# Reordered input loads on the sync queue, four lead rows for the dense edge windows, and all message ReLUs moved to ScalarE

A Trainium2 kernel in raw Bass, reviewed for correctness before it was run.

## The reference

~~~python
import numpy as np
import jax
import jax.numpy as jnp
def _softmax(x, axis=-1):
    return jax.nn.softmax(x, axis=axis)
def _gelu(x):
    return jax.nn.gelu(x, approximate=True)
def _silu(x):
    return jax.nn.silu(x)
def _sigmoid(x):
    return jax.nn.sigmoid(x)
def _layernorm(x, axis=-1, eps=1e-05):
    m = jnp.mean(x, axis=axis, keepdims=True)
    v = jnp.var(x, axis=axis, keepdims=True)
    return (x - m) / jnp.sqrt(v + eps)
def _scatter_add(tgt, idx, src, axis=0):
    return tgt.at[idx].add(src)
def _segment_sum(src, seg, n):
    return jax.ops.segment_sum(src, seg, n)
kernel_name = 'mk_gnn_preln_d1_gnn_r8_93fdd7'
def setup_inputs(seed: int=0):
    np.random.seed(seed)
    _w = jnp.asarray
    def _rec_inputs():
        import jax
        import jax.numpy as jnp
        _gk = jax.random.key(seed)
        x = -0.000202 + 1 * jax.random.normal(jax.random.fold_in(_gk, 1), (6250, 128), jnp.float32)
        _s = jax.random.randint(jax.random.fold_in(_gk, 2), (100000,), 0, 6250, jnp.int32)
        _d = jax.random.randint(jax.random.fold_in(_gk, 3), (100000,), 0, 6250, jnp.int32)
        _loop = jnp.arange(6250, dtype=jnp.int32)
        src = jnp.concatenate([_s, _d, _loop])
        dst = jnp.concatenate([_d, _s, _loop])
        _o = jnp.argsort(dst, stable=True)
        src = src[_o]
        dst = dst[_o]
        edge_type_3 = jax.random.randint(jax.random.fold_in(_gk, 12), (206250,), 0, 3, jnp.int32)
        node_type_3 = jax.random.randint(jax.random.fold_in(_gk, 13), (6250,), 0, 3, jnp.int32)
        return (x, src, dst, edge_type_3, node_type_3)
    x, src, dst, edge_type_3, node_type_3 = _rec_inputs()
    def _L0_gnn_setup():
        import jax, jax.numpy as jnp
        import numpy as np
        N_NODES = 6250
        N_EDGES = 100000
        D = 128
        T = 3
        NODE_IN = D + T * D
        key = jax.random.key(seed)
        ks = jax.random.split(key, 8)
        scale = 0.05
        return {'node_feature': jax.random.normal(ks[0], (N_NODES, D), jnp.float32), 'W_e': jax.random.normal(ks[1], (T, D, D), jnp.float32) * scale, 'b_e': jnp.zeros((T, D), jnp.float32), 'W_n': jax.random.normal(ks[2], (T, D, NODE_IN), jnp.float32) * scale, 'b_n': jnp.zeros((T, D), jnp.float32), 'edge_src': jax.random.randint(ks[3], (N_EDGES,), 0, N_NODES, jnp.int32), 'edge_dst': jax.random.randint(ks[4], (N_EDGES,), 0, N_NODES, jnp.int32), 'edge_type': jax.random.randint(ks[5], (N_EDGES,), 0, T, jnp.int32), 'node_type': jax.random.randint(ks[6], (N_NODES,), 0, T, jnp.int32)}
    _L0_gnn_all = _L0_gnn_setup()
    _L0_gnn_in = {k: v for k, v in _L0_gnn_all.items() if k in ('W_e', 'b_e', 'W_n', 'b_n')}
    del _L0_gnn_all
    return {'x': x, 'src': src, 'dst': dst, 'edge_type_3': edge_type_3, 'node_type_3': node_type_3, 'L0_gnn_W_e': _L0_gnn_in['W_e'], 'L0_gnn_b_e': _L0_gnn_in['b_e'], 'L0_gnn_W_n': _L0_gnn_in['W_n'], 'L0_gnn_b_n': _L0_gnn_in['b_n']}
def reference(x, src, dst, edge_type_3, node_type_3, L0_gnn_W_e, L0_gnn_b_e, L0_gnn_W_n, L0_gnn_b_n):
    import jax
    import jax.numpy as jnp
    def _L0_gnn_ref(node_feature, W_e, b_e, W_n, b_n, edge_src, edge_dst, edge_type, node_type):
        import jax, jax.numpy as jnp
        import numpy as np
        N_NODES = 6250
        N_EDGES = 100000
        D = 128
        T = 3
        NODE_IN = D + T * D
        N, Din = node_feature.shape
        n_types = W_e.shape[0]
        out_dim = W_e.shape[1]
        src = node_feature[edge_src]
        parts = [jax.nn.relu(node_feature)]
        for t in range(n_types):
            msg = jax.nn.relu(src @ W_e[t].T + b_e[t])
            msg = jnp.where((edge_type == t)[:, None], msg, jnp.zeros((), msg.dtype))
            parts.append(jax.ops.segment_sum(msg, edge_dst, num_segments=N))
        agg = jnp.concatenate(parts, axis=1)
        updated = jnp.zeros((N, out_dim), node_feature.dtype)
        for t in range(n_types):
            o = agg @ W_n[t].T + b_n[t]
            updated = jnp.where((node_type == t)[:, None], o, updated)
        return updated + node_feature
    h = jnp.maximum(_layernorm(x, axis=-1), 0.0)
    x = x + _L0_gnn_ref(h, L0_gnn_W_e, L0_gnn_b_e, L0_gnn_W_n, L0_gnn_b_n, src, dst, edge_type_3, node_type_3)
    return x
_drawn_inputs = setup_inputs
def setup_inputs(seed=0):
    import zlib
    import numpy as np
    out = dict(_drawn_inputs(seed))
    spreads = {'L0_gnn_b_e': (0.0, 0.1), 'L0_gnn_b_n': (0.0, 0.1)}
    factors = {}
    for name, (base, spread) in spreads.items():
        noise = np.random.default_rng([zlib.crc32(name.encode()), seed]).standard_normal(out[name].shape)
        drawn = base * np.exp(spread * noise) if base else spread * noise
        out[name] = jnp.asarray(drawn.astype(out[name].dtype))
    for name, factor in factors.items():
        out[name] = (out[name] * factor).astype(out[name].dtype)
    return out
~~~

## The kernel before

This version passed the check below.

Parts that the change does not touch are left out, as marked.

~~~python
import concourse.bass as bass
from concourse import mybir
from contextlib import ExitStack
F32 = mybir.dt.float32
I32 = mybir.dt.int32
BF16 = mybir.dt.bfloat16
F16 = mybir.dt.float16
ALU = mybir.AluOpType
ACT = mybir.ActivationFunctionType
AX_X = mybir.AxisListType.X
P = 128
T = 3
EPS = 1e-5
TPG = 4
GE = TPG * P
UN = 4
HN = 8
CHUNKS = (8, 24)
DEVIATE = (7, 18)
FAR = 1 << 20
PAD_SRC = 2666666
PAD_TYPE = -T * PAD_SRC
BATCHES = 22
BW = 2
WT = 15
WE = WT * P
SLOTS = 6
OFF = (0, 3, 9, 11)
WID = (8, 8, 7, 9)
WS = 9
MID = 9
WG = 20
D_OFF = (0, 4, 8, 12, 16, 20, 24, 29, 32, 35, 39, 43, 47, 51, 55)
D_WID = (9, 9, 8, 8, 8, 7, 7, 6, 7, 8, 8, 8, 8, 8, 9)
D_WS = 9
D_MID = 29
D_AT = 7
SL = 64
CUT = (0, 10, 20, 29, 39, 47, 55, 64)
UNITS = ((0, 1), (2, 3), (4, 5, 6))
OWN = ((0, 1, 2, 3), (5, 6, 7, 8), (10, 11, 12, 13, 14))
CROSS = (4, 9)
BG = BW * len(UNITS)
HALF = 64
LEFT = 32
HB = 49
HOTS = 3
WIDE = 8
WAKE = 10
MC = 7
SLOPE = 15.5
SLACK = 64
AHEAD = 72
def build(nc, x, src, dst, etype, ntype, w_e, b_e, w_n, b_n, out):
    N, D = x.shape
    E = src.shape[0]
    NB = -(-N // P)
    NF = N // P
    NR = N - NF * P
    NR16 = NR // 16 * 16
    G = -(-E // GE)
    GF = E // GE
    ER = E - GF * GE
    TD = T * D
    NW = BATCHES * BW
    E0 = E - NW * WE
    GD = -(-E0 // GE)
    NS = GD
    SF = E0 // GE
    SR = E0 - SF * GE
    PIECES = len(CUT) - 1
    NQ = T * BATCHES
    NA = LEFT + NB * P + SL
    NP = D // P + T
    SB_ = 2
    GB = SB_ + 1
    ES = SB_ * GE
    WC = (WT + 1) // 2
    EW = ES + WC * P
    JT = HB * D_WS
    COUNT = (P, GD - P)
    assert D == P and NR and ER and GF == G - 1 and NB == MC * 7 and NB == HB
    assert SF == GD - 1 and SR and NW <= HALF and BW * SL <= 128 and max(D_WID) == D_WS and WT % 2 == 1
    assert HB * max(z - a for a, z in zip(CUT, CUT[1:])) <= 512 and CUT[-1] == SL
    assert 5 * EW <= T * NA and EW % 4 == 0 and OFF[-1] + WS == WG and D_OFF[-1] + D_WS == SL and T * JT < 2048
    assert LEFT >= D_MID and SLOPE * G * 1.0 <= N and P < GD <= 2 * P
    table = nc.dram_tensor("message_table", [NB * P, TD], F32, kind="Internal").ap()
    table_rows = table.rearrange("n (t d) -> (n t) d", t=T)
    kept_planes = nc.dram_tensor("kept_planes", [(T - 1) * MC, P, MC * 3 * D], BF16, kind="Internal").ap()
    own_hT = nc.dram_tensor("own_hT", [NB, D, P], F32, kind="Internal").ap()
    D0, D1 = 1, NS - 4
    def group_at(s):
        return NS - 1 - s
    DENSE = [("build", k) for k in range(BG)]
# ... lines 95 to 99 left out
    EARLY = BG
    SIZE = {"prod": 3, "finish": 9}
    BUILD_SIZE = (2, 2, 3)
    def size(piece):
        kind, i = piece
        return BUILD_SIZE[i % 3] if kind == "build" else SIZE[kind]
    def dealt(finishing):
        steps = range(D0, D1 + 1)
# ... lines 108 to 135 left out
    HAND = dealt([])
    for _ in range(6):
        HAND = dealt([f + 1 for f in plan(HAND)[4]])
    PROD_STEP, LAST, READY, ORDER, FIN = plan(HAND)
    def pieces(s):
        return HAND.get(s, [])
    LATE = [j for j in range(NB) if FIN[j] > LAST[NQ - 2] + 2]
    SECOND = LATE[1::2]
    def bank_last(j):
        return max([k for k in range(j) if (k in SECOND) == (j in SECOND)], default=None)
    STEPS = FIN[-1] + 3
    ADD_S, ADD_D, THROUGH = [], [], []
# ... lines 148 to 165 left out
    SPLIT = (-1, -1, -1, 0, 0, 0, 2)
# ... lines 167 to 172 left out
    KEEP = [kept_step(k) for k in range((T - 1) * MC)]
    FETCH = [PROD_STEP[((k // MC + 1) * BATCHES - 1) * MC + k % MC] for k in range((T - 1) * MC)]
# ... lines 175 to 178 left out
    with ExitStack() as ctx:
        def sb(name, shape, dt=F32):
            return ctx.enter_context(nc.sbuf_tensor(name, shape, dt))
        def sem(name):
            return ctx.enter_context(nc.semaphore(name))
# ... lines 184 to 189 left out
        def prep(a, k):
            return a[:, k * EW:(k + 1) * EW]
        def near(a):
            return a[:, 0:ES].rearrange("p (b j) -> p b j", b=SB_)
        def far(a):
            return a[:, ES:EW]
        e_src, e_dst, e_typ = (prep(flat, k).bitcast(I32) for k in range(3))
# ... lines 197 to 199 left out
        FW = EW - ES
# ... lines 201 to 203 left out
        AB = HB * BW * SL
        KEPT = [u for own in OWN for u in own]
        JW = HB * sum(D_WID[u] for u in KEPT)
        JAT = {u: HB * sum(D_WID[v] for v in KEPT if v < u) for u in KEPT}
        JB = max(AB, NB * D)
# ... lines 209 to 271 left out
        xr = sb("xr", [P, 4, D])
        slots = sb("slots", [BW * SL, 2, D])
        ps = [ctx.enter_context(nc.psum_tensor(f"ps{i}", [P, 512], F32)) for i in range(8)]
        psT = ps[0:2]
        psH = [ps[2], ps[3], ps[6], ps[7]]
        psE = ps[4:6]
        psS = ps[0]
        psI = ps[1]
# ... lines 280 to 282 left out
        def sums_bank(j):
            return psQ[(NQ - 2) % 2] if j in SECOND else psF
        edges_in = sem("edges_in")
        x_in = [sem(f"x_in{i}") for i in range(3)]
        we_in = sem("we_in")
        wn_in = sem("wn_in")
        bias_in = sem("bias_in")
        small_in = sem("small_in")
        zeroed = sem("zeroed")
        consts = sem("consts")
        windows = sem("windows")
        ident_ok = sem("ident_ok")
        types_ok = sem("types_ok")
        bias_ok = sem("bias_ok")
        pads = sem("pads")
        xpad = sem("xpad")
        dv = sem("dv")
        w_t = sem("w_t")
        w_c = sem("w_c")
        stat = sem("stat")
        var_ok = sem("var_ok")
# ... lines 304 to 318 left out
        hT_ok = sem("hT_ok")
        tab_mm = sem("tab_mm")
        tab_msg = [sem(f"tab_msg{i}") for i in range(UN)]
        tab_out = [sem(f"tab_out{i}") for i in range(UN)]
# ... lines 323 to 369 left out
        fb_one = arena[:, TD:TD + TPG * TD].rearrange("p (u w) -> p u w", u=TPG)
        fb_key = [arena[:, 5 * TD + k * TPG:5 * TD + (k + 1) * TPG] for k in range(2)]
        fb_raw = arena[:, 5 * TD + 4 * TPG:5 * TD + 7 * TPG].bitcast(I32).rearrange("p (a u) -> p a u", a=3)
        fb_idx = arena[:, 5 * TD + 3 * TPG:5 * TD + 4 * TPG].bitcast(I32)
        fb_stage = arena[:, 6 * TD:7 * TD].rearrange("p (t d) -> p t d", t=T)
        ROWS_OUT = [16 * len(range(s, NB, UN)) for s in range(UN)]
        SETS = "AAAAAADDDADADDA"
        IDX, LOW, KEY, PAIR, OK, TYP = 4, 6, 7, 9, 13, 14
        TURN_AT = (22, 24, 26, 28, 30, 32, 34, 36, 41, 42, 44, 45, 46)
        SHARED = 35
        ZEROES = -(-(T * NA - 5 * EW) // GE)
        EDGE_LOADS = 3 * 6 + 2
        CUTS = (0,) + CHUNKS + (NB,)
        def blk(i):
            return slice(i * D, (i + 1) * D)
        def act_has(i):
            return i % 2 == 0 or i < SHARED
        def wide_keys(to, m):
            n = 2 * TPG
            b = (m - PAIR) // 2
            return (to[:, :, b * n:(b + 1) * n].rearrange("p w (c h) -> p c h w", h=2),
                    psE[m % 2][:, :].rearrange("p (c h w) -> p c h w", h=2, w=HALF)[:, :, :, 0:NW])
        def bank_of(i, p):
            return i // 3 * PIECES + p
        def set_sem(m):
            e = SETS[m]
            return turn_a if e == "A" else turn_d, SETS[:m + 1].count(e)
        block = ctx.enter_context(nc.Block())
        @block.sync
        def _(sp):
            for c in range(3):
                a, b = CUTS[c], min(CUTS[c + 1], NF)
                sp.dma_start(xb[:, a * D:b * D],
                             x[a * P:b * P, :].rearrange("(b p) d -> p b d", p=P)).then_inc(x_in[c], 16)
            sp.wait_ge(xpad, 1)
            sp.dma_start(xb[0:NR16, NF * D:NB * D], x[NF * P:NF * P + NR16, :]).then_inc(x_in[2], 16)
            sp.dma_start(xb[NR16:NR, NF * D:NB * D], x[NF * P + NR16:N, :]).then_inc(x_in[2], 16)
            def load_edges(k):
                wide = [e0[E0:E].rearrange("(w x) -> w x", x=WE) for e0 in (dst, src, etype)]
                if k >= 18:
                    h = (k - 18) * HALF
                    sp.dma_start(e_aux[h:h + NW, :].rearrange("w (a j) -> w a j", a=2),
                                 wide[0].rearrange("w (u j) -> w u j", j=P)[:, 0:D_AT + 1:D_AT, :]).then_inc(edges_in, 16)
                    return
                a, b = k // 6, k % 6
                to, e0 = ((e_dst, dst), (e_src, src), (e_typ, etype))[a]
                pairs = wide[a][:, 0:(WT - 1) * P].rearrange("w (c h j) -> w c h j", h=2, j=P)
                here = far(to).rearrange("p (c j) -> p c j", j=P)
                if b == 0:
                    sp.dma_start(near(to)[0:P, 0, :], e0[0:P * GE]
                                 .rearrange("(r j) -> r j", j=GE)).then_inc(edges_in, 16)
                elif b == 1:
                    sp.dma_start(near(to)[0:SF - P, 1, :], e0[P * GE:SF * GE]
                                 .rearrange("(r j) -> r j", j=GE)).then_inc(edges_in, 16)
                elif b == 2:
                    sp.dma_start(near(to)[SF - P:GD - P, 1, 0:SR], e0[SF * GE:E0]
                                 .rearrange("(r j) -> r j", r=1)).then_inc(edges_in, 16)
                elif b < 5:
                    h = b - 3
                    sp.dma_start(here[h * HALF:h * HALF + NW, 0:WC - 1, :], pairs[:, :, h, :]).then_inc(edges_in, 16)
                else:
                    sp.dma_start(here[0:NW, WC - 1, :], wide[a][:, (WT - 1) * P:WE]).then_inc(edges_in, 16)
            sp.wait_ge(pads, 3)
            for i in range(NB):
                sp.wait_ge(hT_ok, i + 1)
                sp.dma_start(own_hT[i, :, :], hT[:, i % HN, :]).then_inc(hT_out[i % HN], 16)
                sp.wait_ge(tab_msg[i % UN], i // UN + 1)
                sp.dma_start(table[i * P:(i + 1) * P, :], msg[:, i % UN, :]).then_inc(tab_out[i % UN], 16)
                for k in range(i, min(i + 1, EDGE_LOADS)):
                    load_edges(k)
            for s in range(HN):
                sp.wait_ge(hT_out[s], 16 * len(range(s, NB, HN)))
            for s in range(UN):
                sp.wait_ge(tab_out[s], ROWS_OUT[s])
            def load_planes(m):
                if m >= 3:
                    sp.wait_ge(m_low, m - 2)
                sp.dma_start(st[m % 3][:, :, :], table[m * MC * P:(m + 1) * MC * P, 0:D]
                             .rearrange("(h p) d -> p h d", p=P)).then_inc(m_in[m % 3], 16)
            def load_raw(k):
                t, c = k // MC + 1, k % MC
                if k == 0:
                    sp.wait_ge(m_low, MC)
                else:
                    sp.wait_ge(k_low, k)
                sp.dma_start(raw[:, :, :], table[c * MC * P:(c + 1) * MC * P, t * D:(t + 1) * D]
# ... lines 456 to 499 left out
        def _(pool):
            pool.iota(iota_p, [[1, P]], base=0, channel_multiplier=0,
                      allow_small_or_imprecise_dtypes=True).then_inc(consts, 1)
            pool.iota(iota_c[:, :], [[0, 1]], base=0, channel_multiplier=1,
                      allow_small_or_imprecise_dtypes=True).then_inc(consts, 1)
            pool.memset(xb[:, NF * D:NB * D], 0.0).then_inc(xpad, 1)
            pool.memset(e_src[:, GE:EW], PAD_SRC).then_inc(pads, 1)
            pool.memset(e_typ[:, GE:EW], PAD_TYPE).then_inc(pads, 1)
            pool.memset(e_aux, FAR)
            pool.memset(e_dst[:, GE:EW], FAR).then_inc(pads, 1)
            pool.iota(bound[:, 0:SB_], [[4 * P, SB_]], base=0, channel_multiplier=4,
                      allow_small_or_imprecise_dtypes=True).then_inc(consts, 1)
            pool.iota(bound[:, SB_:GB], [[0, 1]], base=E0 // P, channel_multiplier=WT,
                      allow_small_or_imprecise_dtypes=True).then_inc(consts, 1)
            pool.iota(iota_j[:, :], [[1, HB * D_WS]], base=1, channel_multiplier=0,
                      allow_small_or_imprecise_dtypes=True).then_inc(consts, 1)
            pool.iota(iota_l[:, :], [[1, P]], base=1, channel_multiplier=0,
                      allow_small_or_imprecise_dtypes=True).then_inc(consts, 1)
            for k in range(ZEROES):
                pool.wait_ge(h_ok, CHUNKS[0] + k + 1)
                a = 5 * EW + k * GE
                pool.memset(flat[:, a:min(a + GE, T * NA)], 0.0).then_inc(acc_zero, 1)
            for done, array in enumerate((1, 0, 3, 2, 4)):
                pool.wait_ge(edge_done, done + 1)
                for k in range(4):
                    a = array * EW + k * EW // 4
                    pool.memset(flat[:, a:a + EW // 4], 0.0).then_inc(acc_zero, 1)
            pool.wait_ge(turn_a, IDX + SB_)
            for s in range(UN):
                pool.wait_ge(tab_out[s], ROWS_OUT[s])
            for s in range(NS):
                if s >= SLOTS:
                    pool.wait_ge(grp_mm, s - (SLOTS - 1))
                for u in range(TPG):
                    pool.indirect_dma_start(
                        out=rows[:, s % SLOTS, u, :], out_offset=None, in_=table_rows,
                        in_offset=bass.IndirectOffsetOnAxis(ap=idx[:, group_at(s), u:u + 1], axis=0),
                    ).then_inc(landed[s % SLOTS], 16)
            pool.wait_ge(ctl_ok, 1)
            rest = pool.value_load(flag[0:1, 0:1], min_val=0, max_val=1)
            with pool.If(rest > 0):
                pool.wait_ge(d_prod, NQ * MC)
                pool.wait_ge(grp_mm, NS)
                pool.wait_ge(d_build, NQ * BW * PIECES)
                pool.iota(fb_iw, [[1, TD]], base=1, channel_multiplier=0,
                          allow_small_or_imprecise_dtypes=True).then_inc(fb_iota, 1)
# ... lines 546 to 556 left out
        def _(pe):
            n = [0]
            def weight(a):
# ... lines 560 to 562 left out
                n[0] += 1
            pe.wait_ge(consts, 6)
            for k in range(WAKE):
                pe.matmul(psE[k % 2][:, 0:HB * WIDE], iota_l[:, :], iota_j[:, 0:HB * WIDE], start=True, stop=True)
# ... lines 567 to 570 left out
            def tr(i):
                pe.wait_ge(h_ok, i + 1)
                pe.transpose(psT[i % 2][:, 0:P], h[:, i % UN, :], ident[:, :]).then_inc(h_t, 1)
            def mm(i):
                s = i % UN
                if i >= UN:
                    pe.wait_ge(tab_msg[s], i // UN)
                if i == 0:
                    pe.wait_ge(hT_ok, 1)
                    pe.matmul(psH[s][:, 0:TD], hT[:, i % HN, :], weT[:, :], start=True, stop=False)
                    pe.wait_ge(bias_ok, 1)
                    pe.matmul(psH[s][:, 0:TD], ones[:, :], be_all[:, :], start=False, stop=True).then_inc(tab_mm, 1)
                    return
                pe.matmul(psH[s][:, 0:TD], ones[:, :], be_all[:, :], start=True, stop=False)
                pe.wait_ge(hT_ok, i + 1)
                pe.matmul(psH[s][:, 0:TD], hT[:, i % HN, :], weT[:, :], start=False, stop=True).then_inc(tab_mm, 1)
            def turn(m, n, cols):
                if m >= 2:
# ... lines 589 to 631 left out
            for k in range(UN):
                pe.wait_ge(tab_msg[k], len(range(k, NB, UN)))
            pe.wait_ge(*set_sem(OK))
            pe.wait_ge(*set_sem(TYP))
# ... lines 636 to 665 left out
            def product(i):
                q, c = divmod(i, MC)
                if c == 0:
                    pe.wait_ge(d_count, BW * PIECES * (q + 1))
                    if q >= 2:
                        pe.wait_ge(acc_add, ADD_D[q - 2])
# ... lines 672 to 680 left out
            def turn_slots(q):
                pe.wait_ge(d_sum, q + 1)
                pe.transpose(psQ[q % 2][:, 3 * D:3 * D + BW * SL], slots[:, q % 2, :],
                             ident[0:BW * SL, 0:BW * SL]).then_inc(d_turn, 1)
            def finish(j):
                i = ORDER[j]
# ... lines 687 to 742 left out
        def _(act):
# ... lines 744 to 747 left out
            act.wait_ge(zeroed, 1)
            act.dma_start(nt_raw[0:NF, :], ntype[0:NF * P].rearrange("(b p) -> b p", p=P)).then_inc(small_in, 16)
            act.dma_start(nt_raw[NF:NB, 0:NR], ntype[NF * P:N].rearrange("(b p) -> b p", b=1)).then_inc(small_in, 16)
            n = [0]
            def weight(o, a):
# ... lines 753 to 762 left out
            def copy_t(i):
                act.wait_ge(h_t, i + 1)
                if i >= HN:
                    act.wait_ge(tab_mm, i - HN + 1)
                    act.wait_ge(hT_out[i % HN], 16 * (i // HN))
                act.copy(hT[:, i % HN, :], psT[i % 2][:, 0:P]).then_inc(hT_ok, 1)
            def relu(i):
                act.wait_ge(tab_mm, i + 1)
                if i >= UN:
                    act.wait_ge(tab_out[i % UN], 16 * (i // UN))
                act.activation(msg[:, i % UN, :], psH[i % UN][:, 0:TD], ACT.Relu).then_inc(tab_msg[i % UN], 1)
            def take(m):
                act.wait_ge(turn_t, m + 1)
                if m < IDX:
                    act.copy(wnT[:, m, :], psE[m % 2][:, 0:TD]).then_inc(turn_a, 1)
                    return
                if m < LOW:
                    b = m - IDX
                    act.copy(idx[:, b * P:b * P + COUNT[b], :].rearrange("p g u -> p u g"),
                             psE[m % 2][:, :].rearrange("p (u g) -> p u g", u=TPG)[:, :, 0:COUNT[b]]).then_inc(turn_a, 1)
                    return
                act.copy(*wide_keys(jkey, m)).then_inc(turn_a, 1)
# ... lines 785 to 790 left out
            norm(0)
            for i in range(NB):
                if i + 1 < NB:
                    if i + 1 in DEVIATE:
                        deviations(DEVIATE.index(i + 1) + 1)
                    if i + 1 in CHUNKS:
                        act.wait_ge(norm_ok, CHUNKS.index(i + 1) + 2)
                    norm(i + 1)
                copy_t(i)
                if i >= 1 and act_has(i - 1):
                    relu(i - 1)
                if i - 1 in TURN_AT and SETS[TURN_AT.index(i - 1)] == "A":
                    take(TURN_AT.index(i - 1))
            relu(NB - 1)
            act.wait_ge(turn_t, TYP + 1)
            act.copy(ntT[:, :], psE[TYP % 2][:, 0:NB]).then_inc(turn_a, 1)
            def counted(i):
                q, k = divmod(i, BG)
                if k == 0 and q >= 2:
                    act.wait_ge(d_prod, (q - 1) * MC)
                for p in UNITS[i % 3]:
                    m, n = bank_of(i, p), CUT[p + 1] - CUT[p]
                    a = k // 3 * SL + CUT[p]
                    act.wait_ge(d_build, m + 1)
                    act.copy(counts[q % 2][:, :, a:a + n],
# ... lines 816 to 892 left out
        def _(dve):
# ... lines 894 to 913 left out
            dve.memset(col_d[:, :, :], 0)
            dve.wait_ge(consts, 2)
            dve.tensor_scalar(ident[:, :], iota_p, iota_c[:, 0:1], None, ALU.is_equal).then_inc(ident_ok, 1)
            for k in range(2):
                link(dve.tensor_scalar(pick[:, k:k + 1], iota_c[0:3, 0:1], float(k + 1), -1.0, ALU.is_ge, ALU.mult))
            dve.wait_ge(consts, 4)
            link(dve.tensor_scalar(upper[:, :], iota_c[:, 0:1], float(HALF), float(WT * HALF), ALU.is_ge, ALU.mult))
            link(dve.tensor_tensor(bound[:, SB_:GB], bound[:, SB_:GB], upper[:, :], ALU.subtract))
            def three_rows(b, to):
                part, top = bias_p, bias_h
                left = bias[b]
                for k in range(2):
# ... lines 926 to 928 left out
                    left = part[:, k, :]
                return dve.tensor_copy(to, left)
            def sums(i):
                dve.bn_stats(stats[:, i % 4, :], xb[:, blk(i)]).then_inc(stat, 1)
            def moments(i):
                dve.wait_ge(stat, i + 1)
                return dve.bn_aggr(mv[:, i, :], stats[:, i % 4, :])
            def chunk_stats(a, b, whole=True):
                sums(a)
                for i in range(a, b):
                    if i + 1 < b:
                        sums(i + 1)
                    m = moments(i)
                if whole:
                    m.then_inc(var_ok, 1)
            def inverses(k):
                a, b = CUTS[k], CUTS[k + 1]
                dve.wait_ge(std_ok, k + 1)
                link(dve.reciprocal(rstd[:, a:b], std[:, a:b]))
                dve.scalar_tensor_tensor(out=nbias[:, a:b], in0=mv[:, a:b, 0], scalar=-1.0, in1=rstd[:, a:b],
                                         op0=ALU.mult, op1=ALU.mult).then_inc(norm_ok, 1)
            def relu(i):
                dve.wait_ge(tab_mm, i + 1)
                if i >= UN:
                    dve.wait_ge(tab_out[i % UN], 16 * (i // UN))
                dve.tensor_scalar(msg[:, i % UN, :], psH[i % UN][:, 0:TD], 0.0, None, ALU.max).then_inc(tab_msg[i % UN], 1)
            dve.wait_ge(x_in[0], 16)
            chunk_stats(CUTS[0], CUTS[1])
            inverses(0)
            dve.wait_ge(bias_in, 32)
            three_rows(0, be_all[0:3, :]).then_inc(bias_ok, 1)
            dve.wait_ge(x_in[1], 16)
            chunk_stats(CUTS[1], CUTS[2])
            dve.wait_ge(x_in[2], 48)
            half = (CUTS[2] + CUTS[3]) // 2
            chunk_stats(CUTS[2], half, False)
            inverses(1)
            chunk_stats(half, CUTS[3])
            def parts(a, u):
                return near(a)[:, :, u * P:(u + 1) * P]
            def tile(a, u):
                return far(a)[:, u * P:(u + 1) * P]
            def level(a):
                return a[:, 0:SB_].unsqueeze(2)
            dve.wait_ge(edges_in, 16 * EDGE_LOADS)
            dve.wait_ge(consts, 6)
            dve.wait_ge(windows, 1)
            dve.scalar_tensor_tensor(out=e_idx, in0=near(e_src), scalar=float(T), in1=near(e_typ),
                                     op0=ALU.mult, op1=ALU.add).then_inc(idx_ok, 1)
            dve.tensor_reduce(mid[:, 0:SB_], parts(e_dst, 2), AX_X, ALU.min)
            dve.tensor_reduce(mid[:, SB_:GB], e_aux[:, P:2 * P], AX_X, ALU.min)
            dve.tensor_reduce(lo[:, 0:SB_], near(e_dst), AX_X, ALU.min)
            link(dve.tensor_reduce(lo[:, SB_:GB], e_aux[:, 0:P], AX_X, ALU.min))
            inverses(2)
            dve.scalar_tensor_tensor(out=lo[:, 0:SB_], in0=mid[:, 0:SB_], scalar=float(MID), in1=lo[:, 0:SB_],
                                     op0=ALU.subtract, op1=ALU.min)
            link(dve.scalar_tensor_tensor(out=lo[:, SB_:GB], in0=mid[:, SB_:GB], scalar=float(D_MID), in1=lo[:, SB_:GB],
                                          op0=ALU.subtract, op1=ALU.min))
            dve.sem_inc(low_ok, 1)
            link(dve.tensor_scalar(bound[:, :], bound[:, :], SLOPE / 4, float(SLACK), ALU.mult, ALU.subtract))
            link(dve.tensor_tensor(mid[:, :], lo[:, :], bound[:, :], ALU.subtract))
            link(dve.tensor_scalar(mid[:, :], mid[:, :], float(SLACK + AHEAD), float(FAR), ALU.is_gt, ALU.mult))
            link(dve.tensor_tensor(bound[:, :], bound[:, :], mid[:, :], ALU.add))
            for u in range(TPG):
                dve.scalar_tensor_tensor(out=parts(e_rel, u), in0=parts(e_dst, u), scalar=float(OFF[u]),
                                         in1=level(lo).to_broadcast([P, SB_, P]),
                                         op0=ALU.subtract, op1=ALU.subtract)
            for u in range(WC):
                dve.scalar_tensor_tensor(out=tile(e_rel, u), in0=tile(e_dst, u), scalar=off_v[:, u:u + 1],
                                         in1=lo[:, SB_:GB].to_broadcast([P, P]), op0=ALU.subtract, op1=ALU.subtract)
            dve.tensor_tensor(near(e_key), near(e_dst), level(bound).to_broadcast([P, SB_, GE]), ALU.is_ge)
            link(dve.tensor_tensor(far(e_key), far(e_dst), bound[:, SB_:GB].to_broadcast([P, FW]), ALU.is_ge))
            dve.sem_inc(edge_done, 1)
            link(dve.scalar_tensor_tensor(out=e_ok, in0=e_rel, scalar=0.0, in1=e_key, op0=ALU.is_ge, op1=ALU.mult))
            for u in range(TPG):
                dve.scalar_tensor_tensor(out=parts(e_ok, u), in0=parts(e_rel, u), scalar=float(WID[u]),
                                         in1=parts(e_ok, u), op0=ALU.is_lt, op1=ALU.mult)
            for u in range(WC):
                m = dve.scalar_tensor_tensor(out=tile(e_ok, u), in0=tile(e_rel, u), scalar=wid_v[:, u:u + 1],
                                             in1=tile(e_ok, u), op0=ALU.is_lt, op1=ALU.mult)
            link(m)
            link(dve.scalar_tensor_tensor(out=near(e_key), in0=near(e_typ), scalar=float(WS),
                                          in1=near(e_rel), op0=ALU.mult, op1=ALU.add))
            dve.scalar_tensor_tensor(out=near(e_key), in0=near(e_key), scalar=1.0, in1=near(e_ok),
                                     op0=ALU.add, op1=ALU.mult).then_inc(key_ok, 1)
            link(dve.tensor_scalar(e_hi, far(e_src), 7, None, ALU.arith_shift_right))
            dve.scalar_tensor_tensor(out=e_jlo[:, 1, :], in0=e_hi, scalar=-float(P), in1=far(e_src),
                                     op0=ALU.mult, op1=ALU.add)
            link(dve.scalar_tensor_tensor(out=e_jlo[:, 0, :], in0=far(e_typ), scalar=float(JT), in1=e_hi,
                                          op0=ALU.mult, op1=ALU.add))
            dve.sem_inc(edge_done, 1)
            link(dve.scalar_tensor_tensor(out=e_jlo[:, 0, :], in0=far(e_rel), scalar=float(HB), in1=e_jlo[:, 0, :],
                                          op0=ALU.mult, op1=ALU.add))
            dve.sem_inc(edge_done, 1)
            link(dve.scalar_tensor_tensor(out=e_jlo[:, 0, :], in0=e_jlo[:, 0, :], scalar=1.0,
                                          in1=far(e_ok), op0=ALU.add, op1=ALU.mult))
            dve.sem_inc(jkey_ok, 1)
            three_rows(1, bn_all[0:3, :])
# ... lines 1027 to 1034 left out
            def dense_hot(i):
                q, k = divmod(i, BG)
                t, b = divmod(q, BATCHES)
                w, kind = b * BW + k // 3, k % 3
                if i >= 3:
                    dve.wait_ge(d_build, bank_of(i - 3, UNITS[kind][-1]) + 1)
                def column_hot(to, u):
                    dve.tensor_scalar(to, iota_j[:, 0:HB * D_WID[u]], float(t * JT), jkey[:, w, u:u + 1],
                                      ALU.add, ALU.is_equal)
                numbers = iota_l[:, :] if i < 2 else iota_n
                for u in OWN[kind]:
                    column_hot(jhot[:, JAT[u]:JAT[u] + HB * D_WID[u]], u)
                if kind < 2:
                    u = CROSS[kind]
# ... lines 1049 to 1054 left out
                dve.tensor_tensor(lhot[:, at:at + n, :], numbers.unsqueeze(1).to_broadcast(full),
                                  lkey[:, w, u:u + n].unsqueeze(2).to_broadcast(full),
                                  ALU.is_equal).then_inc(dhot_ok, 1)
            def taken(m, to, n):
                dve.wait_ge(turn_t, m + 1)
                return to.rearrange("p g u -> p u g"), psE[m % 2][:, :].rearrange("p (u g) -> p u g", u=TPG)[:, :, 0:n]
            def take_low():
                dve.wait_ge(turn_t, LOW + 1)
                got = psE[LOW % 2]
                dve.tensor_scalar(col_s[:, 0:GD], got[0:1, 0:GD], float(LEFT), None, ALU.add)
                dve.tensor_scalar(col_d[:, :, 0:BW], got[0:1, SB_ * P:SB_ * P + NW].rearrange("p (b k) -> p b k", k=BW),
                                  float(LEFT), None, ALU.add).then_inc(turn_d, 1)
            def take_key(b):
                dve.tensor_copy(*taken(KEY + b, key[:, b * P:b * P + COUNT[b], :], COUNT[b])).then_inc(turn_d, 1)
            def take_low_bits(b):
                m = PAIR + 2 * b + 1
                dve.wait_ge(turn_t, m + 1)
                to, got = wide_keys(lkey, m)
                dve.tensor_scalar(to, got, 1.0, None, ALU.add).then_inc(turn_d, 1)
            relu(SHARED)
            link(dve.scalar_tensor_tensor(out=e_ok, in0=e_typ, scalar=0.0, in1=e_ok, op0=ALU.is_lt, op1=ALU.max))
            dve.sem_inc(edge_done, 1)
            relu(SHARED + 2)
            link(dve.tensor_reduce(all_ok[:, :], e_ok, AX_X, ALU.min))
            dve.sem_inc(ok_all, 1)
            dve.sem_inc(edge_done, 1)
            relu(SHARED + 4)
            take_low()
            take_key(0)
            relu(SHARED + 6)
            take_key(1)
            dve.wait_ge(turn_a, 1)
            own = wnT[:, 0, :].rearrange("p (t o) -> p t o", t=T)
            dve.tensor_tensor(own, own, ident[:, :].unsqueeze(1).to_broadcast([P, T, D]), ALU.add)
            relu(SHARED + 8)
            take_low_bits(0)
            dve.wait_ge(small_in, 32)
            dve.tensor_copy(nt_f, nt_raw).then_inc(types_ok, 1)
            relu(SHARED + 10)
            dve.wait_ge(turn_a, SETS[:PAIR + 1].count("A"))
            dve.wait_ge(turn_d, SETS[:PAIR + 2].count("D"))
            dense_hot(0)
            relu(SHARED + 12)
            take_low_bits(1)
            dve.wait_ge(turn_a, SETS[:PAIR + 3].count("A"))
            dve.wait_ge(turn_d, SETS[:PAIR + 4].count("D"))
            dense_hot(1)
            assert SHARED + 12 == NB - 2
            dve.wait_ge(turn_t, OK + 1)
            link(dve.tensor_reduce(rest_row[:, :], psE[OK % 2][0:1, 0:P], AX_X, ALU.min))
            dve.tensor_scalar(flag[:, 0:1], rest_row[:, :], -1.0, 1.0, ALU.mult, ALU.add).then_inc(ctl_ok, 1)
            dve.sem_inc(turn_d, 1)
            cols = [dve.alloc_register(f"col{k}") for k in range(4)]
            dense_cols = [dve.alloc_register(f"dense_col{k}") for k in range(4)]
            def at_col(reg, width):
                return bass.ds(dve.snap(reg, min_val=0, max_val=NA - width), width)
            def add_to(there, sums_, count):
# ... lines 1112 to 1114 left out
            def add(s):
                g = group_at(s)
                if s == 0 or g % 4 == 3:
                    dve.load(cols, col_s[0:1, g - g % 4:g - g % 4 + 4])
                dve.wait_ge(grp_mm, s + 1)
                add_to(acc[:, :, at_col(cols[g % 4], WG)], psS[:, 0:T * WG].rearrange("p (t w) -> p t w", t=T), ADD_S[s])
            def dense_add(q):
                t, b = divmod(q, BATCHES)
                dve.load(dense_cols, col_d[0:1, b, :])
                dve.wait_ge(d_turn, q + 1)
                for k in range(BW):
                    add_to(acc[:, t, at_col(dense_cols[k], SL)], psQ[q % 2][:, 3 * D + k * SL:3 * D + (k + 1) * SL],
                           ADD_D[q] - BW + k + 1)
            def dense_sum(q):
                dve.wait_ge(d_prod, (q + 1) * MC)
# ... lines 1130 to 1202 left out
            with dve.If(rest > 0):
# ... lines 1204 to 1207 left out
                def rest_group(r):
# ... lines 1209 to 1217 left out
                    with dve.Fori(0, NB) as k:
                        dve.tensor_tensor(fb_one, fb_iw.unsqueeze(1).to_broadcast(wide),
                                          fb_key[0].unsqueeze(2).to_broadcast(wide), ALU.is_equal).then_inc(fb_hot, 1)
                        dve.wait_ge(fb_hot, r * NB + (k + 1))
                        dve.tensor_scalar(fb_key[1], fb_key[0], float(TD), None, ALU.subtract)
# ... lines 1223 to 1240 left out
                with dve.Fori(0, NB) as i:
                    dve.wait_ge(fb_h, i + 1)
                    dve.wait_ge(fb_fin, i + 1)
                    for t in range(T):
                        if t:
                            dve.wait_ge(fb_part, i * (T - 1) + t)
                        dve.scalar_tensor_tensor(out=xr[:, 0, :], in0=psF[:, t * D:(t + 1) * D],
                                                 scalar=mask[:, t, bass.ds(i, 1)], in1=xr[:, 0, :],
                                                 op0=ALU.mult, op1=ALU.add).then_inc(fb_part if t < T - 1 else fb_row, 1)
_INS = ["x", "src", "dst", "edge_type_3", "node_type_3", "L0_gnn_W_e", "L0_gnn_b_e", "L0_gnn_W_n", "L0_gnn_b_n"]
def kernel(**inputs):
# ... lines 1252 to 1257 left out
    for name in _INS:
        a = _np.ascontiguousarray(inputs[name])
        arrays[f"in_{name}_dram"] = a
        args.append(nc.dram_tensor(f"in_{name}_dram", a.shape, _mybir.dt.from_np(a.dtype), kind="ExternalInput").ap())
    shape = _np.shape(inputs["x"])
    out = nc.dram_tensor("out_dram", shape, _mybir.dt.float32, kind="ExternalOutput").ap()
# ... lines 1264 to 1267 left out
~~~

## The change

The change brings the edge arrays in before the node table loop and spreads the last chunk of `x` over that loop's first trips, so that the edge loads no longer wait for table stores. The dense windows are loaded as 48 rows instead of 44 by prepending four rows of earlier edges. That gives each DMA a row count divisible by 16 and merges the odd last tile into the even-tile load. The lead rows are marked as padding by GpSimd and skipped wherever the transposed keys and window starts are read. VectorE gives up its share of the message ReLUs to ScalarE, so its edge and key work runs without a break.

~~~diff
--- before.py
+++ after.py
@@ -15,16 +15,18 @@
 GE = TPG * P
 UN = 4
 HN = 8
 CHUNKS = (8, 24)
-DEVIATE = (7, 18)
+XB = 4
+DEVIATE = (6, 18)
 FAR = 1 << 20
 PAD_SRC = 2666666
 PAD_TYPE = -T * PAD_SRC
 BATCHES = 22
 BW = 2
 WT = 15
 WE = WT * P
+LEAD = 4
 SLOTS = 6
 OFF = (0, 3, 9, 11)
 WID = (8, 8, 7, 9)
 WS = 9
@@ -63,8 +65,9 @@
     ER = E - GF * GE
     TD = T * D
     NW = BATCHES * BW
     E0 = E - NW * WE
+    LR = LEAD + NW
     GD = -(-E0 // GE)
     NS = GD
     SF = E0 // GE
     SR = E0 - SF * GE
@@ -79,9 +82,9 @@
     EW = ES + WC * P
     JT = HB * D_WS
     COUNT = (P, GD - P)
     assert D == P and NR and ER and GF == G - 1 and NB == MC * 7 and NB == HB
-    assert SF == GD - 1 and SR and NW <= HALF and BW * SL <= 128 and max(D_WID) == D_WS and WT % 2 == 1
+    assert SF == GD - 1 and SR and LR <= HALF and LR % 16 == 0 and BW * SL <= 128 and max(D_WID) == D_WS and WT % 2 == 1
     assert HB * max(z - a for a, z in zip(CUT, CUT[1:])) <= 512 and CUT[-1] == SL
     assert 5 * EW <= T * NA and EW % 4 == 0 and OFF[-1] + WS == WG and D_OFF[-1] + D_WS == SL and T * JT < 2048
     assert LEFT >= D_MID and SLOPE * G * 1.0 <= N and P < GD <= 2 * P
     table = nc.dram_tensor("message_table", [NB * P, TD], F32, kind="Internal").ap()
@@ -290,8 +293,9 @@
         small_in = sem("small_in")
         zeroed = sem("zeroed")
         consts = sem("consts")
         windows = sem("windows")
+        lead_ok = sem("lead_ok")
         ident_ok = sem("ident_ok")
         types_ok = sem("types_ok")
         bias_ok = sem("bias_ok")
         pads = sem("pads")
@@ -375,69 +379,75 @@
         ROWS_OUT = [16 * len(range(s, NB, UN)) for s in range(UN)]
         SETS = "AAAAAADDDADADDA"
         IDX, LOW, KEY, PAIR, OK, TYP = 4, 6, 7, 9, 13, 14
         TURN_AT = (22, 24, 26, 28, 30, 32, 34, 36, 41, 42, 44, 45, 46)
-        SHARED = 35
         ZEROES = -(-(T * NA - 5 * EW) // GE)
         EDGE_LOADS = 3 * 6 + 2
+        G16 = (SF - P) // 16 * 16
         CUTS = (0,) + CHUNKS + (NB,)
+        X_PARTS = -(-(NF - CHUNKS[1]) // XB)
         def blk(i):
             return slice(i * D, (i + 1) * D)
-        def act_has(i):
-            return i % 2 == 0 or i < SHARED
         def wide_keys(to, m):
             n = 2 * TPG
             b = (m - PAIR) // 2
             return (to[:, :, b * n:(b + 1) * n].rearrange("p w (c h) -> p c h w", h=2),
-                    psE[m % 2][:, :].rearrange("p (c h w) -> p c h w", h=2, w=HALF)[:, :, :, 0:NW])
+                    psE[m % 2][:, :].rearrange("p (c h w) -> p c h w", h=2, w=HALF)[:, :, :, LEAD:LR])
         def bank_of(i, p):
             return i // 3 * PIECES + p
         def set_sem(m):
             e = SETS[m]
             return turn_a if e == "A" else turn_d, SETS[:m + 1].count(e)
         block = ctx.enter_context(nc.Block())
         @block.sync
         def _(sp):
-            for c in range(3):
-                a, b = CUTS[c], min(CUTS[c + 1], NF)
+            def load_x_rows(a, b, c):
                 sp.dma_start(xb[:, a * D:b * D],
                              x[a * P:b * P, :].rearrange("(b p) d -> p b d", p=P)).then_inc(x_in[c], 16)
-            sp.wait_ge(xpad, 1)
-            sp.dma_start(xb[0:NR16, NF * D:NB * D], x[NF * P:NF * P + NR16, :]).then_inc(x_in[2], 16)
-            sp.dma_start(xb[NR16:NR, NF * D:NB * D], x[NF * P + NR16:N, :]).then_inc(x_in[2], 16)
-            def load_edges(k):
-                wide = [e0[E0:E].rearrange("(w x) -> w x", x=WE) for e0 in (dst, src, etype)]
-                if k >= 18:
-                    h = (k - 18) * HALF
-                    sp.dma_start(e_aux[h:h + NW, :].rearrange("w (a j) -> w a j", a=2),
-                                 wide[0].rearrange("w (u j) -> w u j", j=P)[:, 0:D_AT + 1:D_AT, :]).then_inc(edges_in, 16)
-                    return
-                a, b = k // 6, k % 6
-                to, e0 = ((e_dst, dst), (e_src, src), (e_typ, etype))[a]
-                pairs = wide[a][:, 0:(WT - 1) * P].rearrange("w (c h j) -> w c h j", h=2, j=P)
+            arrays = ((e_src, src), (e_typ, etype), (e_dst, dst))
+            def first_groups(to, e0):
+                sp.dma_start(near(to)[0:P, 0, :], e0[0:P * GE]
+                             .rearrange("(r j) -> r j", j=GE)).then_inc(edges_in, 16)
+            def more_groups(to, e0):
+                sp.dma_start(near(to)[0:G16, 1, :], e0[P * GE:(P + G16) * GE]
+                             .rearrange("(r j) -> r j", j=GE)).then_inc(edges_in, 16)
+            def last_groups(to, e0):
+                sp.dma_start(near(to)[G16:SF - P, 1, :], e0[(P + G16) * GE:SF * GE]
+                             .rearrange("(r j) -> r j", j=GE)).then_inc(edges_in, 16)
+                sp.dma_start(near(to)[SF - P:GD - P, 1, 0:SR], e0[SF * GE:E0]
+                             .rearrange("(r j) -> r j", r=1)).then_inc(edges_in, 16)
+            def dense_tiles(e0):
+                return e0[E0 - LEAD * WE:E].rearrange("(w u j) -> w u j", u=WT, j=P)
+            def dense_rows(to, e0):
                 here = far(to).rearrange("p (c j) -> p c j", j=P)
-                if b == 0:
-                    sp.dma_start(near(to)[0:P, 0, :], e0[0:P * GE]
-                                 .rearrange("(r j) -> r j", j=GE)).then_inc(edges_in, 16)
-                elif b == 1:
-                    sp.dma_start(near(to)[0:SF - P, 1, :], e0[P * GE:SF * GE]
-                                 .rearrange("(r j) -> r j", j=GE)).then_inc(edges_in, 16)
-                elif b == 2:
-                    sp.dma_start(near(to)[SF - P:GD - P, 1, 0:SR], e0[SF * GE:E0]
-                                 .rearrange("(r j) -> r j", r=1)).then_inc(edges_in, 16)
-                elif b < 5:
-                    h = b - 3
-                    sp.dma_start(here[h * HALF:h * HALF + NW, 0:WC - 1, :], pairs[:, :, h, :]).then_inc(edges_in, 16)
-                else:
-                    sp.dma_start(here[0:NW, WC - 1, :], wide[a][:, (WT - 1) * P:WE]).then_inc(edges_in, 16)
+                for h in range(2):
+                    sp.dma_start(here[h * HALF:h * HALF + LR, 0:WC - h, :],
+                                 dense_tiles(e0)[:, h:WT:2, :]).then_inc(edges_in, 16)
+            for c in range(2):
+                load_x_rows(CUTS[c], CUTS[c + 1], c)
+            for a in arrays:
+                first_groups(*a)
             sp.wait_ge(pads, 3)
+            for a in arrays:
+                more_groups(*a)
+                dense_rows(*a)
+            for h in range(2):
+                sp.dma_start(e_aux[h * HALF:h * HALF + LR, :].rearrange("w (a j) -> w a j", a=2),
+                             dense_tiles(dst)[:, 0:D_AT + 1:D_AT, :]).then_inc(edges_in, 16)
+            for a in arrays:
+                last_groups(*a)
             for i in range(NB):
                 sp.wait_ge(hT_ok, i + 1)
                 sp.dma_start(own_hT[i, :, :], hT[:, i % HN, :]).then_inc(hT_out[i % HN], 16)
                 sp.wait_ge(tab_msg[i % UN], i // UN + 1)
                 sp.dma_start(table[i * P:(i + 1) * P, :], msg[:, i % UN, :]).then_inc(tab_out[i % UN], 16)
-                for k in range(i, min(i + 1, EDGE_LOADS)):
-                    load_edges(k)
+                if i < X_PARTS:
+                    a = CHUNKS[1] + i * XB
+                    load_x_rows(a, min(a + XB, NF), 2)
+                if i == X_PARTS:
+                    sp.wait_ge(xpad, 1)
+                    sp.dma_start(xb[0:NR16, NF * D:NB * D], x[NF * P:NF * P + NR16, :]).then_inc(x_in[2], 16)
+                    sp.dma_start(xb[NR16:NR, NF * D:NB * D], x[NF * P + NR16:N, :]).then_inc(x_in[2], 16)
             for s in range(HN):
                 sp.wait_ge(hT_out[s], 16 * len(range(s, NB, HN)))
             for s in range(UN):
                 sp.wait_ge(tab_out[s], ROWS_OUT[s])
@@ -508,14 +518,19 @@
             pool.memset(e_aux, FAR)
             pool.memset(e_dst[:, GE:EW], FAR).then_inc(pads, 1)
             pool.iota(bound[:, 0:SB_], [[4 * P, SB_]], base=0, channel_multiplier=4,
                       allow_small_or_imprecise_dtypes=True).then_inc(consts, 1)
-            pool.iota(bound[:, SB_:GB], [[0, 1]], base=E0 // P, channel_multiplier=WT,
+            pool.iota(bound[:, SB_:GB], [[0, 1]], base=E0 // P - LEAD * WT, channel_multiplier=WT,
                       allow_small_or_imprecise_dtypes=True).then_inc(consts, 1)
             pool.iota(iota_j[:, :], [[1, HB * D_WS]], base=1, channel_multiplier=0,
                       allow_small_or_imprecise_dtypes=True).then_inc(consts, 1)
             pool.iota(iota_l[:, :], [[1, P]], base=1, channel_multiplier=0,
                       allow_small_or_imprecise_dtypes=True).then_inc(consts, 1)
+            pool.wait_ge(consts, 6)
+            pool.wait_ge(edges_in, 16 * EDGE_LOADS)
+            for h in range(2):
+                pool.memset(far(e_typ)[h * HALF:h * HALF + LEAD, :], PAD_TYPE).then_inc(lead_ok, 1)
+                pool.wait_ge(lead_ok, h + 1)
             for k in range(ZEROES):
                 pool.wait_ge(h_ok, CHUNKS[0] + k + 1)
                 a = 5 * EW + k * GE
                 pool.memset(flat[:, a:min(a + GE, T * NA)], 0.0).then_inc(acc_zero, 1)
@@ -796,9 +811,9 @@
                     if i + 1 in CHUNKS:
                         act.wait_ge(norm_ok, CHUNKS.index(i + 1) + 2)
                     norm(i + 1)
                 copy_t(i)
-                if i >= 1 and act_has(i - 1):
+                if i >= 1:
                     relu(i - 1)
                 if i - 1 in TURN_AT and SETS[TURN_AT.index(i - 1)] == "A":
                     take(TURN_AT.index(i - 1))
             relu(NB - 1)
@@ -946,25 +961,18 @@
                 dve.wait_ge(std_ok, k + 1)
                 link(dve.reciprocal(rstd[:, a:b], std[:, a:b]))
                 dve.scalar_tensor_tensor(out=nbias[:, a:b], in0=mv[:, a:b, 0], scalar=-1.0, in1=rstd[:, a:b],
                                          op0=ALU.mult, op1=ALU.mult).then_inc(norm_ok, 1)
-            def relu(i):
-                dve.wait_ge(tab_mm, i + 1)
-                if i >= UN:
-                    dve.wait_ge(tab_out[i % UN], 16 * (i // UN))
-                dve.tensor_scalar(msg[:, i % UN, :], psH[i % UN][:, 0:TD], 0.0, None, ALU.max).then_inc(tab_msg[i % UN], 1)
             dve.wait_ge(x_in[0], 16)
             chunk_stats(CUTS[0], CUTS[1])
             inverses(0)
             dve.wait_ge(bias_in, 32)
             three_rows(0, be_all[0:3, :]).then_inc(bias_ok, 1)
             dve.wait_ge(x_in[1], 16)
             chunk_stats(CUTS[1], CUTS[2])
-            dve.wait_ge(x_in[2], 48)
-            half = (CUTS[2] + CUTS[3]) // 2
-            chunk_stats(CUTS[2], half, False)
             inverses(1)
-            chunk_stats(half, CUTS[3])
+            dve.wait_ge(x_in[2], 16 * (X_PARTS + 2))
+            chunk_stats(CUTS[2], CUTS[3])
             def parts(a, u):
                 return near(a)[:, :, u * P:(u + 1) * P]
             def tile(a, u):
                 return far(a)[:, u * P:(u + 1) * P]
@@ -1010,8 +1018,9 @@
             link(dve.scalar_tensor_tensor(out=near(e_key), in0=near(e_typ), scalar=float(WS),
                                           in1=near(e_rel), op0=ALU.mult, op1=ALU.add))
             dve.scalar_tensor_tensor(out=near(e_key), in0=near(e_key), scalar=1.0, in1=near(e_ok),
                                      op0=ALU.add, op1=ALU.mult).then_inc(key_ok, 1)
+            dve.wait_ge(lead_ok, 2)
             link(dve.tensor_scalar(e_hi, far(e_src), 7, None, ALU.arith_shift_right))
             dve.scalar_tensor_tensor(out=e_jlo[:, 1, :], in0=e_hi, scalar=-float(P), in1=far(e_src),
                                      op0=ALU.mult, op1=ALU.add)
             link(dve.scalar_tensor_tensor(out=e_jlo[:, 0, :], in0=far(e_typ), scalar=float(JT), in1=e_hi,
@@ -1061,46 +1070,38 @@
             def take_low():
                 dve.wait_ge(turn_t, LOW + 1)
                 got = psE[LOW % 2]
                 dve.tensor_scalar(col_s[:, 0:GD], got[0:1, 0:GD], float(LEFT), None, ALU.add)
-                dve.tensor_scalar(col_d[:, :, 0:BW], got[0:1, SB_ * P:SB_ * P + NW].rearrange("p (b k) -> p b k", k=BW),
+                dve.tensor_scalar(col_d[:, :, 0:BW], got[0:1, SB_ * P + LEAD:SB_ * P + LR].rearrange("p (b k) -> p b k", k=BW),
                                   float(LEFT), None, ALU.add).then_inc(turn_d, 1)
             def take_key(b):
                 dve.tensor_copy(*taken(KEY + b, key[:, b * P:b * P + COUNT[b], :], COUNT[b])).then_inc(turn_d, 1)
             def take_low_bits(b):
                 m = PAIR + 2 * b + 1
                 dve.wait_ge(turn_t, m + 1)
                 to, got = wide_keys(lkey, m)
                 dve.tensor_scalar(to, got, 1.0, None, ALU.add).then_inc(turn_d, 1)
-            relu(SHARED)
             link(dve.scalar_tensor_tensor(out=e_ok, in0=e_typ, scalar=0.0, in1=e_ok, op0=ALU.is_lt, op1=ALU.max))
             dve.sem_inc(edge_done, 1)
-            relu(SHARED + 2)
             link(dve.tensor_reduce(all_ok[:, :], e_ok, AX_X, ALU.min))
             dve.sem_inc(ok_all, 1)
             dve.sem_inc(edge_done, 1)
-            relu(SHARED + 4)
             take_low()
             take_key(0)
-            relu(SHARED + 6)
             take_key(1)
             dve.wait_ge(turn_a, 1)
             own = wnT[:, 0, :].rearrange("p (t o) -> p t o", t=T)
             dve.tensor_tensor(own, own, ident[:, :].unsqueeze(1).to_broadcast([P, T, D]), ALU.add)
-            relu(SHARED + 8)
             take_low_bits(0)
             dve.wait_ge(small_in, 32)
             dve.tensor_copy(nt_f, nt_raw).then_inc(types_ok, 1)
-            relu(SHARED + 10)
             dve.wait_ge(turn_a, SETS[:PAIR + 1].count("A"))
             dve.wait_ge(turn_d, SETS[:PAIR + 2].count("D"))
             dense_hot(0)
-            relu(SHARED + 12)
             take_low_bits(1)
             dve.wait_ge(turn_a, SETS[:PAIR + 3].count("A"))
             dve.wait_ge(turn_d, SETS[:PAIR + 4].count("D"))
             dense_hot(1)
-            assert SHARED + 12 == NB - 2
             dve.wait_ge(turn_t, OK + 1)
             link(dve.tensor_reduce(rest_row[:, :], psE[OK % 2][0:1, 0:P], AX_X, ALU.min))
             dve.tensor_scalar(flag[:, 0:1], rest_row[:, :], -1.0, 1.0, ALU.mult, ALU.add).then_inc(ctl_ok, 1)
             dve.sem_inc(turn_d, 1)
~~~

## The check

The check is the build for the chip, then a run in the instruction-level simulator with its race detector on. The run must end, and the outputs must be finite and agree with the reference within bounds. The ways it can end:

A. it passes
B. a data race: two accesses to the same memory (SBUF, PSUM or DRAM) that nothing orders, a PSUM bank conflict among them
C. a semaphore race: a wait that different increments can meet, or an increment or clear that is not ordered with a wait and can change what the wait sees
D. deadlock or hang: instructions wait on each other for ever, whether the build finds the cycle, the simulator stops, or the run times out
E. NaN or inf turns up in an output or on the way
F. wrong values: finite, but they differ from the reference by more than the check allows
G. a read of memory that was never written or still holds another tile's data, or an access out of bounds
H. the build refuses the kernel: no space, an operand or instruction that the hardware rules do not allow, or a check of the builder such as low-precision accumulation
I. the chip stops the program with an error

## The review, before the run

Sizes used: E = 206250, E0 = 121770, GD = 238, SF = 237, SR = 426, NW = 44, LR = 48, WC = 8, NB = 49, NF = 48, X_PARTS = 6, G16 = 96.

**Deadlock from the late `x` loads.** This is the first risk, because VectorE now waits for `16 * (X_PARTS + 2)` = 128 on `x_in[2]`, and the last increments come from trip 6 of the sync loop.
- Trip 6 needs `hT_ok` 7 and `tab_msg[2]` 2, which is `relu(6)`. ScalarE runs that at i = 7, after waiting for `norm_ok` 2.
- `norm_ok` 2 comes from `inverses(1)`, which now stands before the `x_in[2]` wait. It needs `std_ok` 2 from the deviations at i = 5, which need only chunk 1.
- Chunk 2's variance is first needed at i = 17, and its inverses at i = 23. No cycle closes.

**`x` counts.** Six parts cover blocks 24 to 47, then come two tail DMAs after `xpad`. That makes 8 × 16 = 128, and the wait is for the full total. `var_ok` still rises once per chunk.

**Edge loads.** There are 3 first, 3 more, 6 dense, 2 `e_aux` and 6 last loads. The total is 20, equal to `EDGE_LOADS`, and both waiters ask for the full 320.
- Rows 0:96, 96:109 and 109 of the second near block are disjoint and complete.
- `first_groups` runs before `pads`, but it writes columns 0:512 while the pad memsets write `GE:EW`.
- Everything that overlaps a pad stands after `sp.wait_ge(pads, 3)`.

**Dense layout.** The source slice holds 48 × 1920 = 92160 elements. `h:WT:2` gives 8 and 7 tiles, matching `0:WC - h`. Tile 14 lands at c = 7 of the lower half, as before. The upper half's c = 7 keeps its padding.

**Row shift.** Window w now sits at row w + 4.
- The bound base is 951 − 60 = 891, so row 4 gives 951, the old value for window 0. The upper half still subtracts 960.
- `wide_keys` takes `LEAD:LR` and `take_low` takes columns 260:304, 44 values each.
- `e_aux` shifts with the rows, so `lo` and `mid` agree.

**Lead rows.** They repeat edges that the sparse part owns, and no key is taken from them. They could only spoil `all_ok`. `PAD_TYPE` makes `e_typ < 0`, which sets their `e_ok` to 1.
- The memset follows the full `edges_in` wait.
- VectorE's first far read of `e_typ` follows `dve.wait_ge(lead_ok, 2)`. Earlier VectorE reads of `e_typ` touch only near columns.
- The start partitions are 0 and 64. Nothing Pool does later is needed by the edge loads.

**ReLUs.** ScalarE runs `relu(i - 1)` for every i ≥ 1 and then `relu(NB - 1)`, so all 49 run and every `tab_msg` count is reached. A take at i = TURN_AT + 1 follows the ReLU for the block whose PE trip holds that turn. VectorE's takes wait on `turn_t`, and the next user of each `psE` bank should wait through `set_sem`. VectorE has fewer waits than before, so no new cycle appears. `psH` banks now have one reader, ordered by `tab_mm` and `tab_msg`. That satisfies the Trainium skill's "PSUM — Partial Sum Buffer" page, which asks for engines to be ordered per bank.

**Least trusted place.** The removed VectorE ReLUs also waited on `tab_mm` up to 48, and so ordered `dense_hot(0)` and `dense_hot(1)` after late normalisations.
- `dense_hot(1)` now follows `turn_a` 8, which is ScalarE at i = 46, and the turn in PE's trip 46. Block 48's `norm` may still be reading `xb`.
- If `jhot` or `lhot` shared the end of `xb`, this would be a race. The allocation is left out.
- The old code did not order `dense_hot(0)` after `norm(47)` or `norm(48)`. `JB = max(AB, NB * D)` also reads like a base that places `jhot` beyond `xb`.
- The explicit waits on `turn_a` and `turn_d` cover `jkey` and `lkey`.

**Names.** `SHARED` and `act_has` have no visible use left. The loop variable `h` now shadows the tensor `h` in the sync and Pool bodies, and no visible line there uses the tensor.

**Numerics.** No formula changes, and valid windows see the same values.

A 0.75, B 0.09, C 0.02, D 0.04, E 0.01, F 0.04, G 0.02, H 0.02, I 0.01

Forecast: A

## The result

The version passed the check. It also gave the right result on a Trainium2 chip.

## Which parts matter

Each of these was run through the same check:

- the change without its part at lines 400 to 518 (from `for c in range(3):`) of the kernel before: deadlocked ("DeadlockException: Deadlock detected! / simulate(): machine quiescent with 66 timeline(s) still parked — deadlock: /   core 0 I-14227: parked on SemWait { wait: SyncWait { sync_type: semaphore, id: 121, ant_name: Some("var_ok"), wait_mode: sem_ge_imm, wait_value: Some(3), wait_reg: None }, receive_overhead_ns: 8 }")

## Why

**The late `x` loads.** VectorE waits `dve.wait_ge(x_in[2], 16 * (X_PARTS + 2))`, which is 128. Blocks 24 to 47 in steps of `XB` = 4 make six parts, issued in sync trips 0 to 5. The two tail DMAs follow in trip 6, so eight DMAs raise exactly 128.

Before those tails, sync trip 6 waits for `hT_ok` 7, which `copy_t(6)` gives in ScalarE's trip 6, and then for `tab_msg[2]` to reach 2, which is `relu(6)`. ScalarE runs `relu(6)` in its trip i = 7, but earlier in that trip it waits for `norm_ok` 2. That increment ends `inverses(1)`, which now stands before VectorE's `x_in[2]` wait. `inverses(1)` needs the deviations that ScalarE starts in trip 5, and of the `x` loads these need only chunks 0 and 1, which are issued up front. On the side of `x`, the chain therefore ends at loads that wait for nothing.

Had `inverses(1)` stayed behind the `x_in[2]` wait, as it did in the kernel before, the chain would close. ScalarE would park in trip 7, sync in trip 6, and VectorE at 96 of 128 (not run).

**The run with a part left out.** With lines 400 to 518 as before, sync issues one load for chunk 2 and two tails, so `x_in[2]` stops at 48. VectorE still asks for 128, and this wait stands before `chunk_stats(CUTS[2], CUTS[3])`, which gives the third `var_ok`. The message shows a timeline parked on `var_ok` with wait value 3, which fits. This is a total that is never reached, rather than a cycle. `lead_ok` would also have no writer in that run, but VectorE comes to that wait later.

**Edge loads.** There are 3 + 3 + 6 + 2 + 6 = 20 loads, equal to `EDGE_LOADS`. `first_groups` may run before `sp.wait_ge(pads, 3)` because it writes columns 0:512 while the pad memsets start at `GE`. All loads that touch padded columns come after that wait. Moving `more_groups` above it would let a pad memset and a load meet on the same bytes (not run).

**Lead rows.** Window w moved to row w + 4. The bound base fell by `LEAD * WT` = 60, so row 4 still gets 951. `wide_keys` and `take_low` read rows `LEAD` to `LR`, 44 windows each. A base left at `E0 // P` would raise every dense window's bound by 60 tiles (not run).

Pool marks the lead rows as padding after the full `edges_in` total, and VectorE takes `dve.wait_ge(lead_ok, 2)` before its first far read of `e_typ`. Placed before the loads, the memset would have been overwritten or would have raced with them (not run).

**ReLUs on ScalarE.** `if i >= 1: relu(i - 1)` and the last `relu(NB - 1)` cover all 49 blocks, so the `tab_msg` counts and `ROWS_OUT` are still reached. The removed VectorE waits on `tab_mm` had also held `dense_hot(1)` back until after `norm(48)`. That wait is gone, and the printed code shows no other that gives the same order. The passing run with the race detector on reports no conflict there, but the placement of `jhot` and `lhot` is left out above.

**Not settled.** Only one part was left out, and it spans the loads, the bound base and the lead memsets together. The row shift, the moved `inverses(1)`, `DEVIATE` and the ReLU move were not run one by one. No timing is shown.

## On a chip

The result states that this version also gave the right result on a Trainium2 chip, so the main question that a simulator pass leaves open has an answer for that run. DMA engines finish in an order of their own there, and the Trainium skill's page "DMA: Bandwidth & Descriptors" says that only the full semaphore total shows that data has landed. By the code, the waits on `x_in[2]` and `edges_in` ask for the full totals.

## The review in hindsight

The forecast was right. The step that decided it was following the `x_in[2]` total back through sync trip 6, `relu(6)` and `norm_ok` 2 to `inverses(1)`, and seeing that `inverses(1)` now stands before the wait. The count of 128 is the same number that the run with a part left out fails to reach.

One statement was loose: "VectorE has fewer waits than before, so no new cycle appears." VectorE lost its ReLU waits, but it gained `dve.wait_ge(lead_ok, 2)` and a larger `x_in[2]` total that now hangs on sync's trip 6. Fewer waits would not rule out a cycle in any case. The two new waits were closed by other paragraphs of the review, so the conclusion stands.

The doubt about `dense_hot(1)` against block 48's `norm` was fairly placed. The old wait for `tab_mm` 48 did order the two, and the passing run reports no conflict there.

## What to carry to other kernels

When loads move into a loop that waits on other engines, recount the semaphore's total and trace the consumer's wait back through that loop. Every result of the consumer that the loop needs, up to the trip that issues the last of the moved loads, must be issued before the consumer's wait in its own program, as `inverses(1)` is here. The producer's number of DMAs and the consumer's total must change together: the run with the old loads and the new total deadlocked.
